# A change to a kernel

A Trainium2 kernel in raw Bass. Each change is traced through the code before it is run; then its result is given, and at the end why.

## The inputs

From the reference program:

~~~python
kernel_name = 'mk_flamingo_gated_d1_seqx_r4_b8c6f4'
~~~

The reference program's inputs, by name, type and shape:

~~~text
x: float32 [128, 128, 256]
ctx_1024: float32 [128, 128, 256]
g_xattn: float32 [1]
g_ffn: float32 [1]
L0_xattn_Wq: float32 [256, 256]
L0_xattn_bq: float32 [256]
L0_xattn_Wk: float32 [256, 256]
L0_xattn_bk: float32 [256]
L0_xattn_Wv: float32 [256, 256]
L0_xattn_bv: float32 [256]
L0_xattn_Wo: float32 [256, 256]
L0_xattn_bo: float32 [256]
L0_ffn_w_gate: float32 [1024, 256]
L0_ffn_w_up: float32 [1024, 256]
L0_ffn_w_down: float32 [256, 1024]
~~~

## The kernel

This version passes the check below. Parts that the changes do not touch are left out, as marked.

~~~python
import concourse.bass as bass
from concourse import mybir
from contextlib import ExitStack
F32 = mybir.dt.float32
F32R = mybir.dt.float32r
F16 = mybir.dt.float16
BF16 = mybir.dt.bfloat16
ALU = mybir.AluOpType
ACT = mybir.ActivationFunctionType
AX = mybir.AxisListType
P = 128
BANK = 512
HI, LO = 0, 1
# ... lines 14 to 20 left out
def flamingo_block(nc, x, ctx_in, g_x, g_f, wq, bq, wk, bk, wv, bv, wo, bo, w_gate, w_up, w_down, out):
    N_SEQ, T, D = x.shape
    INNER = w_gate.shape[0]
    HEADS, HD = 16, D // 16
    DC = D // P
    IC = INNER // P
    HPC = P // HD
    VW = 32
    HALF = INNER // 2
    PAIRS = N_SEQ // 2
    assert T == P and DC == 2 and HALF == BANK and PAIRS > 6
    SCALE = float(HD) ** -0.5
    es = ExitStack()
    with es:
        def sb(name, shape, dt=F32):
            return es.enter_context(nc.sbuf_tensor(name, shape, dt))
        def sem(name):
            return es.enter_context(nc.semaphore(name))
        psum = es.enter_context(nc.psum_tensor("psum", [P, 8 * BANK], F32))
        def bank(b, n=1):
            return psum[:, b * BANK:(b + n) * BANK]
        ident = sb("ident", [P, P])
# ... lines 43 to 48 left out
        w_t = [sb(f"w_t{n}", [P, 2, DC, D], F32R) for n in range(4)]
# ... lines 50 to 55 left out
        bq_c = sb("bq_c", [P, DC])
        bk_c = sb("bk_c", [P, DC])
        bv_c = sb("bv_c", [P, DC])
        bv_b = sb("bv_b", [P, DC, P])
        bo_b = sb("bo_b", [P, D])
        bo_eff = sb("bo_eff", [P, D])
        gates = sb("gates", [P, 2])
        tgates = sb("tgates", [P, 2])
        wabs = sb("wabs", [P, 3])
        wmean = sb("wmean", [P, 3])
        wscale = sb("wscale", [P, 3])
        cst = sb("cst", [P, 4])
# ... lines 68 to 77 stand in the diff
        k_blk = sb("k_blk", [P, 2, DC, 2, HPC, P], F32R)
        v_sb = sb("v_sb", [P, 2, HEADS, VW])
        prob = sb("prob", [P, HEADS, P])
        prob_t = sb("prob_t", [P, HEADS, P])
        o_raw = sb("o_raw", [P, 4 * P])
        o_n = sb("o_n", [P, D])
        o_t = sb("o_t", [P, 2, DC, P], F32R)
        row_max = sb("row_max", [P, HEADS])
        row_rcp = sb("row_rcp", [P, HEADS])
        x1 = sb("x1", [P, 2, D])
# ... lines 88 to 108 left out
        w_hi = sem("w_hi")
        w_lo = sem("w_lo")
# ... lines 111 to 120 left out
        with nc.Block() as block:
# ... lines 122 to 131 left out
            def _(act):
                with nc.allow_non_contiguous_dma(reason="a few hundred bias values"):
                    for dst, src in ((bq_c, bq), (bk_c, bk), (bv_c, bv)):
                        act.dma_start(dst[:, :], src.rearrange("(c p) -> p c", p=P)).then_inc(b_in, 16)
                act.dma_start(bo_b[:, :], bo.rearrange("(a d) -> a d", a=1).to_broadcast((P, D))).then_inc(b_in, 16)
                for n, g in enumerate((g_x, g_f)):
                    act.dma_start(gates[:, n:n + 1], g.rearrange("(a d) -> a d", a=1).to_broadcast((P, 1))).then_inc(b_in, 16)
                act.wait_ge(b_in, 6 * 16)
                nc.scalar.activation(tgates[:, :], gates[:, :], ACT.Tanh).then_inc(tg_done, 1)
# ... lines 141 to 148 stand in the diff
                nc.gpsimd.memset(causal[:, :], 0.0).then_inc(made, 1)
                pool.wait_ge(made, 2)
                nc.gpsimd.affine_select(out=ident[:, :], in_=ones[:, :], compare_op=ALU.is_equal, fill=0.0, base=0,
                                        pattern=[[1, P]], channel_multiplier=-1).then_inc(made, 1)
                pool.wait_ge(made, 3)
                nc.gpsimd.tensor_copy(ident16[:, :], ident[:, :])
                nc.gpsimd.tensor_copy(identb[:, :], ident[:, :])
# ... lines 156 to 165 left out
            def _(pe):
# ... lines 167 to 181 left out
                for n in range(3):
# ... lines 183 to 188 left out
                    for k in range(IC):
                        for c in range(DC):
                            if n < 2:
                                src, at = g_tern[:, n, k * D + c * P:k * D + (c + 1) * P], c * INNER + k * P
                            else:
                                src, at = g_tern[:, n, c * INNER + k * P:c * INNER + (k + 1) * P], k * D + c * P
                            last = nc.tensor.transpose(dst[:, at:at + P], src, ident16[:, :])
                    last.then_inc(g_tr, 1)
            @block.vector
            def _(dve):
                steps = [0]
                def link(ins):
                    steps[0] += 1
# ... lines 202 to 207 stand in the diff
                    nc.vector.tensor_reduce(out=wabs[:, n:n + 1], in_=g_nat[:, n, :], axis=AX.X, op=ALU.add,
                                            apply_absolute_value=True).then_inc(abs_done, 1)
# ... lines 210 to 220 stand in the diff
                nc.vector.scalar_tensor_tensor(out=bo_eff[:, :], in0=bo_b[:, :], scalar=tgates[:, 0:1],
                                               in1=bank(4)[:, 0:D], op0=ALU.mult, op1=ALU.add)
                dve.wait_ge(abs_mm, 1)
                link(nc.vector.tensor_scalar(wmean[:, :], bank(5)[:, 0:3], 1.0 / (INNER * D), QUANT_MIN, ALU.mult, ALU.max))
                link(nc.vector.reciprocal(wscale[:, :], wmean[:, :]))
                link(nc.vector.tensor_scalar(cst[:, 0:1], wmean[:, 0:1], 0.5 / QMAX, None, ALU.mult))
                link(nc.vector.tensor_scalar(cst[:, 1:2], cst[:, 0:1], wmean[:, 1:2], 1.0 / QMAX, ALU.mult, ALU.mult))
                link(nc.vector.tensor_scalar(cst[:, 2:3], wmean[:, 2:3], tgates[:, 1:2], 1.0 / QMAX, ALU.mult, ALU.mult))
                for n in range(3):
                    v = g_nat[:, n, :]
                    link(nc.vector.tensor_scalar(v, v, wscale[:, n:n + 1], 1.0, ALU.mult, ALU.min))
                    link(nc.vector.tensor_scalar(v, v, -1.0, ROUND32, ALU.max, ALU.add))
                    nc.vector.tensor_scalar(g_tern[:, n, :], v, -ROUND32, None, ALU.add).then_inc(tern, 1)
                for n, dst in enumerate((wg_t, wu_t, wd_t)):
                    dve.wait_ge(g_tr, n + 1)
                    nc.vector.tensor_copy(dst[:, :, :].rearrange("p a b -> p (a b)"),
                                          bank((6, 0, 2)[n], 2).bitcast(F16)).then_inc(g_ev, 1)
# ... lines 238 to 244 stand in the diff
        ln1_sm = sem("ln1_sm")
        ln1_rs = sem("ln1_rs")
        xn_ok = sem("xn_ok")
        xn_tr, xn_hi, xn_lo = sem("xn_tr"), sem("xn_hi"), sem("xn_lo")
        k_mm, k_hi, k_lo = sem("k_mm"), sem("k_hi"), sem("k_lo")
        q_mm, q_hi, q_lo = sem("q_mm"), sem("q_hi"), sem("q_lo")
        v_mm, v_ok = sem("v_mm"), sem("v_ok")
# ... lines 252 to 258 stand in the diff
        pv_mm = [sem("pv_mm0"), sem("pv_mm1")]
        o_ok = sem("o_ok")
        on_tr, on_rc, on_ok = sem("on_tr"), sem("on_rc"), sem("on_ok")
        ot_tr, ot_hi, ot_lo = sem("ot_tr"), sem("ot_hi"), sem("ot_lo")
        xo_mm, x1_ok = sem("xo_mm"), sem("x1_ok")
        ln2_st, ln2_ag, ln2_sm, ln2_rs, xc_ok = sem("ln2_st"), sem("ln2_ag"), sem("ln2_sm"), sem("ln2_rs"), sem("xc_ok")
        xs_1, xs_2, xs_3, xs_4 = sem("xs_1"), sem("xs_2"), sem("xs_3"), sem("xs_4")
        xq_ok, xq_tr, xqt_ok = sem("xq_ok"), sem("xq_tr"), sem("xqt_ok")
# ... lines 267 to 272 left out
        dn_mm, y_ok = sem("dn_mm"), sem("y_ok")
        S_B = [bank(0, 2), bank(2, 2)]
        GATE, UP = bank(4), bank(5)
# ... lines 276 to 282 stand in the diff
        def wait(eng, s, value):
            if not isinstance(value, int) or value > 0:
                eng.wait_ge(s, value)
        held = sem("held")
# ... lines 287 to 295 stand in the diff
                return self.even + (4 - 2 * back)
        def sections(even, first=0, last=0):
            n = even if isinstance(even, int) else None
            got = []
            for s in range(2):
                t = None if n is None else n + s
                got.append(Section(
                    even, s,
                    proj=n is None or n // 2 + 1 < PAIRS,
                    attn=t is None or 0 <= t < N_SEQ,
# ... lines 306 to 312 stand in the diff
                for c in sections(2 * i):
                    body(c)
            with eng.Fori(4, 2 * (PAIRS - 2), 2) as even:
                for c in sections(even):
                    body(c)
            for i in range(PAIRS - 2, PAIRS + 2):
                for c in sections(2 * i):
                    body(c)
        with nc.Block() as block:
# ... lines 322 to 357 stand in the diff
                    sp.wait_ge(y_st[s], 32 * PAIRS)
            @block.tensor
            def _(pe):
                def scores(c, half):
                    if half == 0:
                        pe.wait_ge(q_hi, c.even + 2)
                        pe.wait_ge(q_lo, c.even + 2)
                        pe.wait_ge(kb_ld, c.even * (8 * HPC) + 16 * HPC)
                    wait(pe, p_ok[half], c.tile(1))
                    for b in range(2):
                        dst = S_B[half][:, b * BANK:(b + 1) * BANK]
# ... lines 369 to 372 left out
                        last = nc.tensor.matmul(dst, identb[:, :], causal[:, :], start=False, stop=True)
                    last.then_inc(s_mm[half], 1)
                def probs_t(c, half):
                    pe.wait_ge(s_exp[half], c.tile(0))
                    for n in range(HPC):
                        last = nc.tensor.transpose(S_B[half][:, n * P:(n + 1) * P], prob[:, HPC * half + n, :], ident[:, :])
                    last.then_inc(p_tr[half], 1)
                def values(c, half):
# ... lines 381 to 388 stand in the diff
                        last = nc.tensor.matmul(B6[VW * j:VW * (j + 1), g * P:(g + 1) * P], v_sb[:, c.s, n, :],
                                                prob_t[:, n, :], start=True, stop=True)
                    last.then_inc(pv_mm[half], 1)
                def out_natural(c):
                    pe.wait_ge(o_ok, c.tile(1))
                    for g in range(4):
                        last = nc.tensor.transpose(B6[:, g * P:(g + 1) * P], o_raw[:, g * P:(g + 1) * P], ident[:, :])
                    last.then_inc(on_tr, 1)
                def out_t(c):
                    pe.wait_ge(on_ok, c.tile(1))
                    for ic in range(DC):
                        last = nc.tensor.transpose(OT_PS[:, ic * P:(ic + 1) * P], o_n[:, ic * P:(ic + 1) * P], ident[:, :])
                    last.then_inc(ot_tr, 1)
                def out_proj(c):
                    pe.wait_ge(ot_hi, c.tile(1))
                    pe.wait_ge(ot_lo, c.tile(1))
                    wait(pe, y_ok, c.tile(3))
                    n = 0
                    for ic in range(DC):
                        for a, w in TERMS:
                            last = nc.tensor.matmul(XO_PS, o_t[:, a, ic, :], w_t[3][:, w, ic, :],
                                                    start=n == 0, stop=n == 3 * DC - 1)
                            n += 1
                    last.then_inc(xo_mm, 1)
                def inputs_t(c):
                    if c.s == 0:
                        pe.wait_ge(c_ld, c.even * 16 + 64)
                        src, done = c_in, ctx_tr
# ... lines 417 to 447 stand in the diff
                            for a, w in TERMS:
                                last = nc.tensor.matmul(B7[:, s * D:(s + 1) * D], c_t[:, a, ic, s * P:(s + 1) * P],
                                                        w_t[2][:, w, ic, :], start=n == 0, stop=n == 3 * DC - 1)
                                n += 1
                    last.then_inc(v_mm, 2)
                def gate_up(c, half):
# ... lines 454 to 459 stand in the diff
                        for ic in range(DC):
                            last = nc.tensor.matmul(dst, xq_t[:, ic, :], w[:, ic, half * HALF:(half + 1) * HALF],
                                                    start=ic == 0, stop=ic == DC - 1)
                    last.then_inc(gu_mm[half], 1)
                def hidden_t(c):
                    pe.wait_ge(hq_ok, c.tile(3))
                    for k in range(IC):
                        last = nc.tensor.transpose(T16[:, k * P:(k + 1) * P], hq[:, k * P:(k + 1) * P], ident16[:, :])
                    last.then_inc(h_tr, 1)
                def down(c):
# ... lines 470 to 477 stand in the diff
                def quant_t(c):
                    pe.wait_ge(xq_ok, c.tile(2))
                    wait(pe, h_ok[1], c.tile(3))
                    for ic in range(DC):
                        last = nc.tensor.transpose(XQ16[:, ic * P:(ic + 1) * P], xq[:, ic * P:(ic + 1) * P], ident16[:, :])
                    last.then_inc(xq_tr, 1)
                def body(c):
                    if c.attn:
# ... lines 486 to 530 stand in the diff
                    nc.scalar.copy(prob_t[:, HPC * half:HPC * (half + 1), :].rearrange("p h k -> p (h k)"),
                                   S_B[half]).then_inc(p_ok[half], 1)
                def tanh(c, half):
# ... lines 534 to 536 left out
                    wait(act, gu_ok[half], c.tile(3))
                    nc.scalar.activation(th[:, half, :], GATE, ACT.Tanh, scale=sm[:, c.s, 4:5]).then_inc(th_ok[half], 1)
                def out_t(c):
# ... lines 540 to 565 stand in the diff
                def values(c):
                    act.wait_ge(pv_mm[1], c.tile(0))
                    wait(act, on_tr, c.tile(1))
# ... lines 569 to 574 stand in the diff
                    act.wait_ge(xq_tr, c.tile(2))
                    nc.scalar.activation(xq_t[:, :, :].rearrange("p c t -> p (c t)"), XQ16[:, 0:D], ACT.Copy,
                                         bias=-ROUND16).then_inc(xqt_ok, 1)
                def body(c):
                    if c.ffn:
                        quant_t(c)
# ... lines 581 to 605 stand in the diff
                        project_v(c)
                walk(act, body)
            @block.vector
# ... lines 609 to 623 stand in the diff
                    nc.vector.reciprocal(row_rcp[:, :], on[:, :, HD]).then_inc(on_rc, 1)
                    dve.wait_ge(on_rc, c.tile(1))
                    wait(dve, ot_tr, c.tile(2))
                    nc.vector.tensor_tensor(o_n[:, :].rearrange("p (h d) -> p h d", d=HD), on[:, :, 0:HD],
                                            row_rcp[:, :].unsqueeze(2).to_broadcast((P, HEADS, HD)), ALU.mult).then_inc(on_ok, 1)
                def gated(c, half):
                    dve.wait_ge(th_ok[half], c.tile(2))
                    wait(dve, h_ok[half], c.tile(3))
                    nc.vector.scalar_tensor_tensor(out=gu[:, half, :], in0=th[:, half, :], scalar=1.0, in1=UP,
                                                   op0=ALU.add, op1=ALU.mult).then_inc(gu_ok[half], 1)
                    dve.wait_ge(gu_ok[half], c.tile(2))
                    wait(dve, hq_ok, c.tile(3))
                    nc.vector.tensor_tensor(h[:, half, :], gu[:, half, :], GATE, ALU.mult).then_inc(h_ok[half], 1)
                def out_t(c):
# ... lines 638 to 653 stand in the diff
                    hold(dve)
                    nc.vector.bn_aggr(out=mv2[:, :], in_=st2[:, :]).then_inc(ln2_ag, 1)
                    dve.wait_ge(ln2_ag, c.tile(1))
                    wait(dve, xc_ok, c.tile(2))
                    nc.vector.tensor_scalar(ln2[:, 1:2], mv2[:, 1:2], LN_EPS, None, ALU.add)
                    nc.vector.tensor_scalar(ln2[:, 0:1], mv2[:, 0:1], -1.0, None, ALU.mult).then_inc(ln2_sm, 1)
                def row_scales(c):
# ... lines 661 to 671 left out
                    nc.vector.tensor_scalar(sm[:, t, 3:4], sm[:, t, 2:3], ln2[:, 2:3], QMAX, ALU.mult, ALU.mult).then_inc(xs_4, 1)
                def hidden_scales(c):
                    t = c.s
                    nc.vector.tensor_scalar(sm[:, t, 5:6], sm[:, t, 1:2], sm[:, t, 1:2], cst[:, 1:2], ALU.mult, ALU.mult).then_inc(hs_0, 1)
# ... lines 676 to 680 left out
                    nc.vector.tensor_scalar(sm[:, t, 7:8], sm[:, t, 6:7], sm[:, t, 5:6], QUANT_MIN, ALU.mult, ALU.max).then_inc(hs_2, 1)
                    dve.wait_ge(hs_2, c.tile(2))
                    nc.vector.reciprocal(sm[:, t, 8:9], sm[:, t, 7:8]).then_inc(hs_3, 1)
# ... lines 684 to 696 stand in the diff
                    dve.wait_ge(hs_5, c.tile(3))
                    wait(dve, y_st[t], c.even * 16 + (32 * c.s - 64))
                    nc.vector.scalar_tensor_tensor(out=y[:, t, :], in0=DOWN, scalar=sm[:, t, 10:11], in1=x1[:, t, :],
                                                   op0=ALU.mult, op1=ALU.add).then_inc(y_ok, 1)
                def first_norm(c):
                    dve.wait_ge(x_ld, c.even * 16 + 64)
                    wait(dve, xn_ok, c.pair(1))
                    for s in range(2):
                        nc.vector.bn_stats(out=st1[:, s, :], in_=x_in[:, s, :]).then_inc(ln1_st, 1)
                    dve.wait_ge(ln1_st, c.pair(0))
                    hold(dve)
                    for s in range(2):
                        nc.vector.bn_aggr(out=mv1[:, s, :], in_=st1[:, s, :]).then_inc(ln1_ag, 1)
                    dve.wait_ge(ln1_ag, c.pair(0))
                    nc.vector.tensor_scalar(ln1[:, :, 0], mv1[:, :, 0], -1.0, None, ALU.mult)
                    nc.vector.tensor_scalar(ln1[:, :, 1], mv1[:, :, 1], LN_EPS, None, ALU.add).then_inc(ln1_sm, 2)
# ... lines 713 to 750 stand in the diff
                        nc.gpsimd.tensor_tensor(ln1[:, s, 2:3], ln1[:, s, 1:2], minus_half[:, :], ALU.pow).then_inc(ln1_rs, 1)
                    pool.wait_ge(ln1_rs, c.pair(0))
                    wait(pool, xn_tr, c.pair(1))
                    hold(pool)
                    for s in range(2):
                        nc.gpsimd.tensor_scalar(xn[:, s, :], x_in[:, s, :], ln1[:, s, 0:1], ln1[:, s, 2:3],
                                                ALU.add, ALU.mult).then_inc(xn_ok, 1)
                def centre(c):
                    t = 1 - c.s
                    pool.wait_ge(ln2_sm, c.tile(1))
                    wait(pool, xs_4, c.tile(2))
# ... lines 762 to 764 left out
                def quantise(c):
                    t = 1 - c.s
                    pool.wait_ge(xs_4, c.tile(1))
                    wait(pool, xq_tr, c.tile(2))
                    hold(pool)
                    nc.gpsimd.tensor_scalar(xq[:, :], xc[:, :], sm[:, t, 3:4], ROUND16, ALU.mult, ALU.add).then_inc(xq_ok, 1)
                def quantise_hidden(c):
                    pool.wait_ge(hs_4, c.tile(2))
                    wait(pool, h_tr, c.tile(3))
                    hold(pool)
                    nc.gpsimd.tensor_scalar(hq[:, :], h[:, :, :].rearrange("p a b -> p (a b)"), sm[:, c.s, 9:10], ROUND16,
                                            ALU.mult, ALU.add).then_inc(hq_ok, 1)
                def split(whole, parts, hi_ok, lo_ok, c):
                    hi, lo = parts
# ... lines 779 to 813 stand in the diff
def kernel(**inputs):
    import numpy as np
# ... lines 816 to 827 left out
~~~

## The check

Each version is built for the chip and then run in the instruction-level simulator with its race detector on. The run must end, and the outputs must be finite and agree with the reference within bounds. A version can fail by a data race, a semaphore race, a deadlock, NaN or inf, wrong values, a read of memory that it has not written, or a refusal by the build. The simulator fills memory that was never written with NaN and refuses most reads of bytes that still belong to an earlier tile.

## Change 1, to the kernel above

~~~diff
--- before.py
+++ after.py
@@ -68,10 +68,13 @@
         x_in = sb("x_in", [P, 2, D])
         c_in = sb("c_in", [P, 2, D])
         xb = sb("xb", [P, 2, D])
+        x_res = sb("x_res", [P, 2, D])
         xn = sb("xn", [P, 2, D])
+        x_f = sb("x_f", [P, DC * 2 * P])
         xn_t = sb("xn_t", [P, 2, DC, 2 * P], F32R)
         c_f = sb("c_f", [P, DC * 2 * P])
         c_t = sb("c_t", [P, 2, DC, 2 * P], F32R)
+        q_f = sb("q_f", [P, DC * 2 * P])
         q_t = sb("q_t", [P, 2, DC, 2, P], F32R)
         k_f = sb("k_f", [P, DC * 2 * P])
         k_t = sb("k_t", [P, 2, DC, 2, P], F32R)
@@ -141,8 +144,8 @@
                 act.wait_ge(tg_done, 1)
                 for n in range(4):
                     act.wait_ge(w_tr, n + 1)
-                    nc.scalar.activation(w_t[n][:, HI].rearrange("p c o -> p (c o)"), bank(n), ACT.Copy if n < 3 else ACT.Identity,
-                                         scale=1.0 if n < 3 else tgates[:, 0:1]).then_inc(w_hi, 1)
+                    nc.scalar.activation(w_t[n][:, HI].rearrange("p c o -> p (c o)"), bank(n), ACT.Identity,
+                                         scale=(SCALE, 1.0, 1.0, tgates[:, 0:1])[n]).then_inc(w_hi, 1)
             @block.gpsimd
             def _(pool):
                 nc.gpsimd.memset(ones[:, :], 1.0).then_inc(made, 1)
@@ -202,6 +205,7 @@
                     ins.then_inc(dset, 1)
                     dve.wait_ge(dset, steps[0])
                 dve.wait_ge(b_in, 6 * 16)
+                link(nc.vector.tensor_scalar(bq_c[:, :], bq_c[:, :], SCALE, None, ALU.mult))
                 nc.vector.tensor_copy(bv_b[:, :, :], bv_c[:, :].unsqueeze(2).to_broadcast((P, DC, P))).then_inc(bvb_done, 1)
                 for n in range(3):
                     dve.wait_ge(g_in[n], 16)
@@ -210,11 +214,8 @@
                 for n in range(4):
                     dve.wait_ge(w_hi, n + 1)
                     lo, hi = (w_t[n][:, part].rearrange("p c o -> p (c o)") for part in (LO, HI))
-                    if n < 3:
-                        nc.vector.tensor_tensor(lo, bank(n), hi.bitcast(F32), ALU.subtract).then_inc(w_lo, 1)
-                    else:
-                        nc.vector.scalar_tensor_tensor(out=lo, in0=bank(n), scalar=tgates[:, 0:1], in1=hi.bitcast(F32),
-                                                       op0=ALU.mult, op1=ALU.subtract).then_inc(w_lo, 1)
+                    nc.vector.scalar_tensor_tensor(out=lo, in0=bank(n), scalar=(SCALE, 1.0, 1.0, tgates[:, 0:1])[n],
+                                                   in1=hi.bitcast(F32), op0=ALU.mult, op1=ALU.subtract).then_inc(w_lo, 1)
                 nc.vector.tensor_scalar(wo_f[:, :, :].rearrange("p c o -> p (c o)"), bank(3), tgates[:, 0:1], None,
                                         ALU.mult).then_inc(wof_done, 1)
                 dve.wait_ge(bo_mm, 1)
@@ -238,7 +239,8 @@
                 dve.wait_ge(g_ev, 3)
         x_ld, c_ld, kb_ld = sem("x_ld"), sem("c_ld"), sem("kb_ld")
         y_st = [sem("y_st0"), sem("y_st1")]
-        ctx_cp, k_cp = sem("ctx_cp"), sem("k_cp")
+        ctx_cp, k_cp, xn_cp, q_cp = sem("ctx_cp"), sem("k_cp"), sem("xn_cp"), sem("q_cp")
+        res_ok = sem("res_ok")
         ctx_tr, ctx_hi, ctx_lo = sem("ctx_tr"), sem("ctx_hi"), sem("ctx_lo")
         ln1_st = sem("ln1_st")
         ln1_ag = sem("ln1_ag")
@@ -252,7 +254,7 @@
         xb_ok = sem("xb_ok")
         s_mm = [sem("s_mm0"), sem("s_mm1")]
         s_max = [sem("s_max0"), sem("s_max1")]
-        s_sub = [sem("s_sub0"), sem("s_sub1")]
+        s_sub = sem("s_sub")
         s_exp = [sem("s_exp0"), sem("s_exp1")]
         p_tr = [sem("p_tr0"), sem("p_tr1")]
         p_ok = [sem("p_ok0"), sem("p_ok1")]
@@ -276,7 +278,7 @@
         DOWN = bank(7)[:, 0:D]
         XQ16 = bank(4).bitcast(F16)
         T16 = bank(5).bitcast(F16)
-        B6, B7 = bank(6), bank(7)
+        IN_T, B6, B7 = bank(4), bank(6), bank(7)
         OT_PS, XO_PS = bank(6)[:, 0:D], bank(7)[:, D:2 * D]
         X_V = x.rearrange("(n s) t d -> n t s d", s=2)
         C_V = ctx_in.rearrange("(n s) t d -> n t s d", s=2)
@@ -287,9 +289,9 @@
         def hold(eng):
             eng.sem_inc(held, 1)
         class Section:
-            def __init__(self, even, s, proj=True, attn=True, outp=True, ffn=True, down=True, more_ctx=True):
+            def __init__(self, even, s, proj=True, attn=True, outp=True, ffn=True, down=True, more=True):
                 self.even, self.s = even, s
-                self.proj, self.attn, self.outp, self.ffn, self.down, self.more_ctx = proj, attn, outp, ffn, down, more_ctx
+                self.proj, self.attn, self.outp, self.ffn, self.down, self.more = proj, attn, outp, ffn, down, more
             def tile(self, back):
                 return self.even + (self.s + 1 - back)
             def pair(self, back):
@@ -306,7 +308,7 @@
                     outp=t is None or 1 <= t <= N_SEQ,
                     ffn=t is None or 2 <= t < N_SEQ + 2,
                     down=t is None or 3 <= t < N_SEQ + 3,
-                    more_ctx=n is None or n // 2 + 2 < PAIRS))
+                    more=n is None or n // 2 + 2 < PAIRS))
             return got
         def walk(eng, body):
             for i in (-1, 0, 1):
@@ -322,36 +324,41 @@
             @block.sync
             def _(sp):
                 def load_x(c):
-                    wait(sp, xn_ok, c.pair(1))
-                    wait(sp, xb_ok, c.pair(1))
-                    sp.dma_start(x_in[:, :, :], X_V[pair_at(c, 1)]).then_inc(x_ld, 32)
+                    wait(sp, xn_ok, c.pair(0))
+                    hold(sp)
+                    wait(sp, xb_ok, c.pair(0))
+                    hold(sp)
+                    sp.dma_start(x_in[:, :, :], X_V[c.even // 2 + 2]).then_inc(x_ld, 32)
                 def load_ctx(c):
                     wait(sp, ctx_tr, c.pair(0))
-                    sp.dma_start(c_in[:, :, :], C_V[pair_at(c, 2)]).then_inc(c_ld, 32)
-                def pair_at(c, ahead):
-                    return c.even // 2 + ahead if isinstance(c.even, int) else c.even // 2 + ahead
+                    hold(sp)
+                    sp.dma_start(c_in[:, :, :], C_V[c.even // 2 + 2]).then_inc(c_ld, 32)
                 def spread_k(c):
                     wait(sp, k_hi, c.pair(0))
+                    hold(sp)
                     wait(sp, k_lo, c.pair(0))
+                    hold(sp)
                     wait(sp, s_mm[1], c.even + 2)
+                    hold(sp)
                     for g in range(HPC):
                         rows = slice(HD * g, HD * (g + 1))
                         sp.dma_start(k_blk[rows, :, :, :, g, :].rearrange("p a c s k -> p (a c s) k").bitcast(F32),
                                      k_t[rows, :, :, :, :].rearrange("p a c s k -> p (a c s) k").bitcast(F32)).then_inc(kb_ld, 16)
                 def store(c):
                     wait(sp, y_ok, c.tile(3))
+                    hold(sp)
                     tile = c.even + (c.s - 3)
                     sp.dma_start(out[tile], y[:, 1 - c.s, :]).then_inc(y_st[1 - c.s], 32)
                 def body(c):
-                    if c.s == 0:
-                        if c.more_ctx:
-                            load_ctx(c)
-                        if c.proj:
-                            load_x(c)
-                    elif c.proj:
+                    if c.s == 0 and c.more:
+                        load_ctx(c)
+                    if c.s == 1 and c.proj:
                         spread_k(c)
                     if c.down:
                         store(c)
+                    if c.s == 1 and c.more:
+                        load_x(c)
+                sp.dma_start(x_in[:, :, :], X_V[0]).then_inc(x_ld, 32)
                 sp.dma_start(c_in[:, :, :], C_V[0]).then_inc(c_ld, 32)
                 walk(sp, body)
                 for s in range(2):
@@ -381,8 +388,7 @@
                     if half == 0:
                         pe.wait_ge(v_ok, c.even + 2)
                         if c.proj:
-                            for read in ((ctx_cp,) if c.s == 0 else (xn_hi, xn_lo)):
-                                pe.wait_ge(read, c.pair(0))
+                            pe.wait_ge(k_cp if c.s == 0 else q_cp, c.pair(0))
                     pe.wait_ge(p_ok[half], c.tile(0))
                     for n in range(HPC * half, HPC * (half + 1)):
                         g, j = n // 4, n % 4
@@ -417,31 +423,31 @@
                     else:
                         pe.wait_ge(xn_ok, c.pair(0))
                         src, done = xn, xn_tr
-                    if c.outp:
-                        pe.wait_ge(on_ok, c.tile(1))
+                    if c.ffn:
+                        pe.wait_ge(xqt_ok, c.tile(2))
                     for ic in range(DC):
                         for s in range(2):
                             at = ic * 2 * P + s * P
-                            last = nc.tensor.transpose(B6[:, at:at + P], src[:, s, ic * P:(ic + 1) * P], ident[:, :])
+                            last = nc.tensor.transpose(IN_T[:, at:at + P], src[:, s, ic * P:(ic + 1) * P], ident[:, :])
                     last.then_inc(done, 2)
                 def project_qk(c):
                     src, n_w, done = (c_t, 1, k_mm) if c.s == 0 else (xn_t, 0, q_mm)
                     for s_ in (ctx_hi, ctx_lo) if c.s == 0 else (xn_hi, xn_lo):
                         pe.wait_ge(s_, c.pair(0))
                     if c.outp:
-                        pe.wait_ge(x1_ok, c.tile(1))
+                        pe.wait_ge(ot_lo, c.tile(1))
                     for oc in range(DC):
                         n = 0
                         for ic in range(DC):
                             for a, w in TERMS:
-                                last = nc.tensor.matmul(B7[:, oc * 2 * P:(oc + 1) * 2 * P],
+                                last = nc.tensor.matmul(B6[:, oc * 2 * P:(oc + 1) * 2 * P],
                                                         w_t[n_w][:, w, ic, oc * P:(oc + 1) * P], src[:, a, ic, :],
                                                         start=n == 0, stop=n == 3 * DC - 1)
                                 n += 1
                     last.then_inc(done, 2)
                 def project_v(c):
-                    pe.wait_ge(q_hi, c.pair(0))
-                    pe.wait_ge(q_lo, c.pair(0))
+                    if c.outp:
+                        pe.wait_ge(x1_ok, c.tile(1))
                     for s in range(2):
                         n = 0
                         for ic in range(DC):
@@ -454,6 +460,8 @@
                     if half == 0:
                         pe.wait_ge(xqt_ok, c.tile(2))
                         wait(pe, ht_ok, c.tile(3))
+                        if c.proj:
+                            pe.wait_ge(ctx_cp if c.s == 0 else xn_cp, c.pair(0))
                     else:
                         pe.wait_ge(h_ok[0], c.tile(2))
                     for dst, w in ((GATE, wg_t), (UP, wu_t)):
@@ -470,8 +478,8 @@
                     pe.wait_ge(ht_ok, c.tile(3))
                     if c.s == 0 and c.attn:
                         pe.wait_ge(v_ok, c.even + 2)
-                    elif c.s == 1 and c.proj:
-                        pe.wait_ge(k_cp, c.pair(0))
+                    elif c.s == 1:
+                        pe.wait_ge(x1_ok, c.tile(2))
                     for k in range(IC):
                         last = nc.tensor.matmul(DOWN, h_t[:, k * P:(k + 1) * P], wd_t[:, k, :], start=k == 0, stop=k == IC - 1)
                     last.then_inc(dn_mm, 1)
@@ -486,45 +494,49 @@
                         scores(c, 0)
                     if c.ffn:
                         quant_t(c)
+                    if c.outp:
+                        out_natural(c)
                     if c.down:
                         hidden_t(c)
-                    if c.outp:
-                        out_natural(c)
                     if c.attn:
                         scores(c, 1)
+                    if c.proj:
+                        inputs_t(c)
+                    if c.outp:
+                        out_t(c)
+                    if c.attn:
+                        probs_t(c, 0)
                     if c.down:
                         down(c)
-                    if c.outp:
-                        out_t(c)
                     if c.ffn:
                         gate_up(c, 0)
-                    if c.attn:
-                        probs_t(c, 0)
                     if c.outp:
                         out_proj(c)
                     if c.proj:
-                        inputs_t(c)
+                        project_qk(c)
+                    if c.ffn:
+                        gate_up(c, 1)
                     if c.attn:
                         values(c, 0)
-                    if c.ffn:
-                        gate_up(c, 1)
-                    if c.proj and c.s == 1:
-                        project_qk(c)
-                    if c.attn:
                         probs_t(c, 1)
-                    if c.proj and c.s == 0:
-                        project_qk(c)
-                    if c.attn:
-                        values(c, 1)
                     if c.proj and c.s == 1:
                         project_v(c)
+                    if c.attn:
+                        values(c, 1)
                 walk(pe, body)
             @block.scalar
             def _(act):
-                def exp(c, half):
-                    act.wait_ge(s_sub[half], c.tile(0))
-                    v = prob[:, HPC * half:HPC * (half + 1), :]
-                    nc.scalar.activation(v, v, ACT.Exp, scale=SCALE).then_inc(s_exp[half], 1)
+                def exp(c):
+                    act.wait_ge(s_sub, c.tile(0))
+                    v = prob[:, 0:HPC, :]
+                    nc.scalar.activation(v, v, ACT.Exp).then_inc(s_exp[0], 1)
+                def exp_heads(c):
+                    act.wait_ge(s_max[1], c.tile(0))
+                    wait(act, p_tr[1], c.tile(1))
+                    for n in range(HPC):
+                        last = nc.scalar.activation(prob[:, HPC + n, :], S_B[1][:, n * P:(n + 1) * P], ACT.Exp,
+                                                    bias=row_max[:, HPC + n:HPC + n + 1])
+                    last.then_inc(s_exp[1], 1)
                 def probs_out(c, half):
                     act.wait_ge(p_tr[half], c.tile(0))
                     wait(act, pv_mm[half], c.tile(1))
@@ -540,26 +552,21 @@
                     act.wait_ge(ot_tr, c.tile(1))
                     nc.scalar.copy(o_t[:, HI].rearrange("p c q -> p (c q)"), OT_PS).then_inc(ot_hi, 1)
                 def inputs_t(c):
-                    if c.s == 0:
-                        act.wait_ge(ctx_tr, c.pair(0))
-                        wait(act, ctx_lo, c.pair(1))
-                        nc.scalar.copy(c_f[:, :], B6).then_inc(ctx_cp, 2)
-                    else:
-                        act.wait_ge(xn_tr, c.pair(0))
-                        nc.scalar.copy(xn_t[:, HI].rearrange("p c q -> p (c q)"), B6).then_inc(xn_hi, 2)
+                    read, dst, free, done = (ctx_tr, c_f, ctx_lo, ctx_cp) if c.s == 0 else (xn_tr, x_f, xn_lo, xn_cp)
+                    act.wait_ge(read, c.pair(0))
+                    wait(act, free, c.pair(1))
+                    nc.scalar.copy(dst[:, :], IN_T).then_inc(done, 2)
                 def project_qk(c):
-                    if c.s == 0:
-                        act.wait_ge(k_mm, c.pair(0))
-                        wait(act, k_lo, c.pair(1))
-                    else:
-                        act.wait_ge(q_mm, c.pair(0))
+                    read, dst, bias, free, done = (k_mm, k_f, bk_c, k_lo, k_cp) if c.s == 0 else (q_mm, q_f, bq_c, q_lo, q_cp)
+                    act.wait_ge(read, c.pair(0))
+                    wait(act, free, c.pair(1))
                     for oc in range(DC):
                         cols = slice(oc * 2 * P, (oc + 1) * 2 * P)
-                        if c.s == 0:
-                            nc.scalar.activation(k_f[:, cols], B7[:, cols], ACT.Identity, bias=bk_c[:, oc:oc + 1]).then_inc(k_cp, 1)
-                        else:
-                            nc.scalar.activation(q_t[:, HI, oc].rearrange("p s t -> p (s t)"), B7[:, cols],
-                                                 ACT.Identity, bias=bq_c[:, oc:oc + 1]).then_inc(q_hi, 1)
+                        nc.scalar.activation(dst[:, cols], B6[:, cols], ACT.Identity, bias=bias[:, oc:oc + 1]).then_inc(done, 1)
+                def keep_residual(c):
+                    act.wait_ge(xb_ok, c.even + (2 if c.s == 0 else 3))
+                    wait(act, x1_ok, c.tile(1))
+                    nc.scalar.copy(x_res[:, 1 - c.s, :], xb[:, 1 - c.s, :]).then_inc(res_ok, 1)
                 def hidden_t(c):
                     act.wait_ge(h_tr, c.tile(3))
                     nc.scalar.activation(h_t[:, :], T16, ACT.Copy, bias=-ROUND16).then_inc(ht_ok, 1)
@@ -569,6 +576,7 @@
                     nc.scalar.copy(o_raw[:, :], B6).then_inc(o_ok, 1)
                 def project_v(c):
                     act.wait_ge(v_mm, c.pair(0))
+                    wait(act, pv_mm[1], c.tile(0))
                     nc.scalar.copy(v_sb[:, :, :, 0:HD].rearrange("p s h d -> p (s h) d"),
                                    B7.rearrange("p (a d) -> p a d", d=HD)).then_inc(v_ok, 2)
                 def quant_t(c):
@@ -581,25 +589,25 @@
                     if c.down:
                         hidden_t(c)
                     if c.attn:
-                        exp(c, 0)
+                        exp(c)
+                    if c.proj:
+                        inputs_t(c)
                     if c.outp:
                         out_t(c)
+                    if c.attn:
+                        exp_heads(c)
                     if c.ffn:
                         tanh(c, 0)
                     if c.attn:
                         probs_out(c, 0)
                     if c.proj:
-                        inputs_t(c)
-                    if c.attn:
-                        exp(c, 1)
+                        project_qk(c)
                     if c.ffn:
                         tanh(c, 1)
-                    if c.proj and c.s == 1:
-                        project_qk(c)
                     if c.attn:
                         probs_out(c, 1)
-                    if c.proj and c.s == 0:
-                        project_qk(c)
+                    if (c.s == 0 and c.attn) or (c.s == 1 and c.proj):
+                        keep_residual(c)
                     if c.attn:
                         values(c)
                     if c.proj and c.s == 1:
@@ -609,15 +617,16 @@
             def _(dve):
                 def top(c, half):
                     dve.wait_ge(s_mm[half], c.tile(0))
+                    if half == 1:
+                        wait(dve, s_exp[1], c.tile(1))
                     nc.vector.tensor_reduce(out=row_max[:, HPC * half:HPC * (half + 1)],
                                             in_=S_B[half].rearrange("p (h k) -> p h k", k=P), axis=AX.X,
-                                            op=ALU.max).then_inc(s_max[half], 1)
-                def shift(c, half):
-                    dve.wait_ge(s_max[half], c.tile(0))
-                    wait(dve, p_tr[half], c.tile(1))
-                    nc.vector.tensor_tensor(prob[:, HPC * half:HPC * (half + 1), :], S_B[half].rearrange("p (h k) -> p h k", k=P),
-                                            row_max[:, HPC * half:HPC * (half + 1)].unsqueeze(2).to_broadcast((P, HPC, P)),
-                                            ALU.subtract).then_inc(s_sub[half], 1)
+                                            op=ALU.max, negate=True).then_inc(s_max[half], 1)
+                def shift(c):
+                    dve.wait_ge(s_max[0], c.tile(0))
+                    wait(dve, p_tr[0], c.tile(1))
+                    nc.vector.tensor_tensor(prob[:, 0:HPC, :], S_B[0].rearrange("p (h k) -> p h k", k=P),
+                                            row_max[:, 0:HPC].unsqueeze(2).to_broadcast((P, HPC, P)), ALU.add).then_inc(s_sub, 1)
                 def out_natural(c):
                     dve.wait_ge(on_tr, c.tile(1))
                     on = B6.rearrange("p (h w) -> p h w", w=VW)
@@ -638,16 +647,12 @@
                     dve.wait_ge(ot_hi, c.tile(1))
                     nc.vector.tensor_tensor(o_t[:, LO].rearrange("p c q -> p (c q)"), OT_PS,
                                             o_t[:, HI].rearrange("p c q -> p (c q)").bitcast(F32), ALU.subtract).then_inc(ot_lo, 1)
-                def inputs_t(c):
-                    dve.wait_ge(xn_hi, c.pair(0))
-                    nc.vector.tensor_tensor(xn_t[:, LO].rearrange("p c q -> p (c q)"), B6,
-                                            xn_t[:, HI].rearrange("p c q -> p (c q)").bitcast(F32), ALU.subtract).then_inc(xn_lo, 2)
                 def residual(c):
                     t = 1 - c.s
                     dve.wait_ge(xo_mm, c.tile(1))
-                    dve.wait_ge(xb_ok, c.tile(1))
+                    dve.wait_ge(res_ok, c.tile(1))
                     wait(dve, y_ok, c.tile(3))
-                    nc.vector.tensor_tensor(x1[:, t, :], XO_PS, xb[:, t, :], ALU.add).then_inc(x1_ok, 1)
+                    nc.vector.tensor_tensor(x1[:, t, :], XO_PS, x_res[:, t, :], ALU.add).then_inc(x1_ok, 1)
                     dve.wait_ge(x1_ok, c.tile(1))
                     nc.vector.bn_stats(out=st2[:, :], in_=x1[:, t, :]).then_inc(ln2_st, 1)
                     dve.wait_ge(ln2_st, c.tile(1))
@@ -684,13 +689,6 @@
                     dve.wait_ge(hs_3, c.tile(2))
                     nc.vector.tensor_scalar(sm[:, t, 10:11], sm[:, t, 7:8], cst[:, 2:3], None, ALU.mult).then_inc(hs_5, 1)
                     nc.vector.tensor_scalar(sm[:, t, 9:10], sm[:, t, 8:9], sm[:, t, 5:6], QMAX, ALU.mult, ALU.mult).then_inc(hs_4, 1)
-                def project_qk(c):
-                    dve.wait_ge(q_hi, c.pair(0))
-                    for oc in range(DC):
-                        nc.vector.scalar_tensor_tensor(out=q_t[:, LO, oc].rearrange("p s t -> p (s t)"),
-                                                       in0=B7[:, oc * 2 * P:(oc + 1) * 2 * P], scalar=bq_c[:, oc:oc + 1],
-                                                       in1=q_t[:, HI, oc].rearrange("p s t -> p (s t)").bitcast(F32),
-                                                       op0=ALU.add, op1=ALU.subtract).then_inc(q_lo, 1)
                 def result(c):
                     t = 1 - c.s
                     dve.wait_ge(dn_mm, c.tile(3))
@@ -713,38 +711,35 @@
                 def body(c):
                     if c.attn:
                         top(c, 0)
-                        shift(c, 0)
+                        shift(c)
                     if c.outp:
                         out_natural(c)
-                    if c.proj and c.s == 1:
-                        first_norm(c)
                     if c.attn:
                         top(c, 1)
+                    if c.outp:
+                        out_t(c)
                     if c.down:
                         result(c)
-                    if c.outp:
-                        out_t(c)
-                    if c.attn:
-                        shift(c, 1)
+                    if c.proj and c.s == 0:
+                        first_norm(c)
                     if c.ffn:
                         gated(c, 0)
                     if c.outp:
                         residual(c)
-                    if c.proj and c.s == 1:
-                        inputs_t(c)
                     if c.ffn:
                         gated(c, 1)
                     if c.outp:
                         row_scales(c)
-                    if c.proj and c.s == 1:
-                        project_qk(c)
                     if c.ffn:
                         hidden_scales(c)
                 walk(dve, body)
             @block.gpsimd
             def _(pool):
-                def add_bias(c, pair_slot):
-                    nc.gpsimd.tensor_tensor(xb[:, pair_slot, :], x_in[:, pair_slot, :], bo_eff[:, :], ALU.add).then_inc(xb_ok, 1)
+                def add_bias(c):
+                    pool.wait_ge(x_ld, c.even * 16 + 64)
+                    wait(pool, res_ok, c.even + 2)
+                    for s in range(2):
+                        nc.gpsimd.tensor_tensor(xb[:, s, :], x_in[:, s, :], bo_eff[:, :], ALU.add).then_inc(xb_ok, 1)
                 def first_norm(c):
                     pool.wait_ge(ln1_sm, c.pair(0))
                     for s in range(2):
@@ -779,35 +774,41 @@
                     nc.gpsimd.tensor_scalar(hi, whole, 1.0, 0.0, ALU.mult, ALU.add).then_inc(hi_ok, 2)
                     pool.wait_ge(hi_ok, c.pair(0))
                     nc.gpsimd.tensor_tensor(lo, whole, hi.bitcast(F32), ALU.subtract).then_inc(lo_ok, 2)
-                def split_ctx(c):
-                    pool.wait_ge(ctx_cp, c.pair(0))
-                    wait(pool, v_mm, c.pair(1))
+                def split_inputs(c):
+                    if c.s == 0:
+                        pool.wait_ge(ctx_cp, c.pair(0))
+                        wait(pool, v_mm, c.pair(1))
+                        whole, dst, hi_ok, lo_ok = c_f, c_t, ctx_hi, ctx_lo
+                    else:
+                        pool.wait_ge(xn_cp, c.pair(0))
+                        whole, dst, hi_ok, lo_ok = x_f, xn_t, xn_hi, xn_lo
                     hold(pool)
-                    split(c_f[:, :], [c_t[:, n].rearrange("p c q -> p (c q)") for n in (HI, LO)], ctx_hi, ctx_lo, c)
-                def split_k(c):
-                    pool.wait_ge(k_cp, c.pair(0))
-                    wait(pool, kb_ld, c.even * (8 * HPC) + 16 * HPC)
+                    split(whole[:, :], [dst[:, n].rearrange("p c q -> p (c q)") for n in (HI, LO)], hi_ok, lo_ok, c)
+                def split_qk(c):
+                    if c.s == 0:
+                        pool.wait_ge(k_cp, c.pair(0))
+                        wait(pool, kb_ld, c.even * (8 * HPC) + 16 * HPC)
+                        whole, dst, hi_ok, lo_ok = k_f, k_t, k_hi, k_lo
+                    else:
+                        pool.wait_ge(q_cp, c.pair(0))
+                        whole, dst, hi_ok, lo_ok = q_f, q_t, q_hi, q_lo
                     hold(pool)
-                    split(k_f[:, :], [k_t[:, n].rearrange("p c s q -> p (c s q)") for n in (HI, LO)], k_hi, k_lo, c)
+                    split(whole[:, :], [dst[:, n].rearrange("p c s q -> p (c s q)") for n in (HI, LO)], hi_ok, lo_ok, c)
                 def body(c):
+                    if c.proj:
+                        split_inputs(c)
+                    if c.proj and c.s == 0:
+                        first_norm(c)
                     if c.proj and c.s == 1:
-                        first_norm(c)
-                    if c.proj and c.s == 0:
-                        split_ctx(c)
+                        add_bias(c)
                     if c.outp:
                         centre(c)
-                    if c.s == 0 and c.attn:
-                        wait(pool, x1_ok, c.tile(1))
-                        add_bias(c, 1)
-                    if c.proj and c.s == 1:
-                        wait(pool, x1_ok, c.tile(1))
-                        add_bias(c, 0)
+                    if c.proj:
+                        split_qk(c)
                     if c.outp:
                         quantise(c)
                     if c.ffn:
                         quantise_hidden(c)
-                    if c.proj and c.s == 0:
-                        split_k(c)
                 walk(pool, body)
 _INS = ['x', 'ctx_1024', 'g_xattn', 'g_ffn', 'L0_xattn_Wq', 'L0_xattn_bq', 'L0_xattn_Wk', 'L0_xattn_bk', 'L0_xattn_Wv',
         'L0_xattn_bv', 'L0_xattn_Wo', 'L0_xattn_bo', 'L0_ffn_w_gate', 'L0_ffn_w_up', 'L0_ffn_w_down']
~~~

### Trace

1. Hunks in order.
- New SBUF: `x_res`, `x_f`, `q_f`, 2 KiB per partition each.
- Setup: SCALE goes into `w_t[0]` HI and LO and into `bq_c`.
- Semaphores: `xn_cp`, `q_cp`, `res_ok` are new, and `s_sub` becomes single. `IN_T` is bank 4.
- SP: `load_x` moves to s=1, two pairs ahead, plus an initial load. `load_ctx` and `spread_k` gain holds.
- PE: input transposes go to bank 4, q/k projection to bank 6, v stays in bank 7. The waits in `values`, `gate_up` and `down` change, and the body is reordered.
- ACT: `exp_heads` reads S_B[1] with a bias. Inputs and q/k are copied to f32 buffers. `keep_residual` is new.
- DVE: `top` negates, `shift` serves half 0 only, and the input and q splits are gone. `first_norm` moves to s=0.
- Pool: `split_inputs` and `split_qk` cover both sides, and `add_bias` does both slots.

2. Numbers. `tile(b)` = even+s+1-b and `pair(b)` = even+4-2b. HD is 16, HPC is 8. Let t = even+s: attention handles tile t, output projection t-1, ffn t-2, down t-3. Projection in pair `even` prepares pair even+2.

3. Does x arrive with the right count? The initial DMA gives x_ld=32, and even=-2 waits -32+64=32. At (-2,1) `load_x` waits xn_ok>=2 and xb_ok>=2, then loads X_V[1], and even=0 waits 64. Both readers in Pool are covered. DVE's bn_stats is covered through ln1_sm before xn_ok. `more` stops at pair PAIRS-1. `c_ld` follows the same count, guarded by ctx_tr. No two x_ld DMAs are in flight together.

4. Residual chain. (-2,1): `add_bias` skips res_ok>=0, xb_ok becomes 2. ACT waits xb_ok>=1, copies slot 0 (tile 0), res_ok=1. (0,0): waits xb_ok>=2, copies slot 1 (tile 1), res_ok=2. (0,1): `add_bias` waits res_ok>=2, so both old slots have been read. ACT then waits xb_ok>=3 and x1_ok>=1 and copies tile 2. `residual` at (0,1) reads `x_res[:, 0]` under res_ok>=1, which is tile 0. At (2,0) it reads slot 1 under res_ok>=2, and ACT overwrites that slot only after x1_ok>=2. Last trip: s=0 runs while attn holds, s=1 while proj holds, giving 2*PAIRS copies for as many tiles. The slots agree.

5. Bank 4. Quant_t writes XQ16 after h_ok[1] at tile(3), and ACT reads it. `inputs_t` then waits xqt_ok. `gate_up(0)` waits ctx_cp or xn_cp. What of sections with no ffn, t=-2..1? At (-2,1) PE reaches `inputs_t` after its own `project_qk` waited ctx_hi, which Pool raises only after ctx_cp. At (0,0) the wait on xn_hi plays that part. ACT's tanh and DVE's GATE read are separated by th_ok and gu_ok.

6. Bank 6. Order: out_natural (o_ok), out_t (on_ok), project_qk (ot_lo), values (k_cp or q_cp). `ot_lo` follows ot_hi, so both readers are finished. Without outp, does q at (-2,1) overwrite k while ACT reads it? PE waits xn_hi. Pool's `split_inputs` at (-2,1) comes after its `split_qk` at (-2,0), which waited k_cp>=2. At (0,0) ctx_hi comes after Pool's q_cp wait. When proj is false, out_proj has already waited ot_hi and ot_lo.

7. Bank 7. `down` must follow the previous residual's read. s=1 waits x1_ok tile(2)=t-1, exactly that count. s=0 waits v_ok, and project_v waited x1_ok before writing. At t=N_SEQ (s=0, no attn) no such wait exists. However, hidden_t waited hq_ok, which needs hs_4, issued on DVE after residual and result of t-1. The same chain protects t=N_SEQ+2. `out_proj` waits y_ok tile(3), so DOWN is read. At t=2 that is skipped; its ot_hi wait comes from ACT after `project_v`, and the Trainium skill's TensorE page gives ACT strict FIFO. `values(0)` in (0,0) had waited v_ok>=2 for the first pair. The accumulation groups in bank 7 run one after another, so clearing bits costs nothing.

8. Score banks. `exp_heads` reads banks 2-3 after s_max[1], and DVE reads them no more. probs_t(1) waits s_exp[1]. row_max's second half is rewritten only after s_exp[1] tile(1). The prob half waits p_tr[1]. Half 0 keeps s_max, s_sub, s_exp. With `negate=True`, ADD and `bias=row_max` both subtract the maximum, and SCALE=0.25 is already in q. The mask is no longer multiplied by 0.25, which only strengthens it. Its fill value is in left-out lines.

9. New f32 copies. x_f waits xn_lo, q_f waits q_lo, each pair(1). xn_t is rewritten after xn_cp, and ACT had waited q_mm of the previous pair earlier. q_t is rewritten after q_cp of (even,1), whose matmuls follow both scores of that section. c_t waits v_mm. Split views are 512 columns in the order c, s, q on both sides. q_hi and q_lo rise by 2 per pair, as scores expects. ACT project_v also waits pv_mm[1] tile(0)=even+2 before v_sb.

10. k spreading. (-2,1) waits k_hi and k_lo >=2, eight DMAs give kb_ld=128, and (0,0) waits 0+128. s_mm[1]>=even+2 is the second tile's scores, so k_blk is free.

11. Is there a cycle?
- PE `project_qk` needs Pool's split, which is first in Pool's section and needs only ctx_cp/xn_cp and old counts.
- ACT inputs_t precedes ACT out_t, as on PE.
- DVE result precedes residual, matching down before out_proj. gate_up(1) needs h_ok[0], which needs tanh(0), issued before ACT's project_qk wait.
- DVE first_norm at (even,0) needs a load issued at (even-2,1), whose xb_ok needs res_ok from (even-2,0).
- Pool centre needs ln2_sm, and residual needs res_ok two sections old. PE's project_v wait on x1_ok follows its own out_proj.
- SP's store waits y_ok of its own section and load_x follows it, with nothing in that section needing the new load. Nothing closes.

12. Setup. `link` on bq_c follows b_in>=96, and the only printed readers are in the second block. LO equals bank times the same scalar minus HI. GpSimd touches only SBUF in the new operations. The 6 KiB growth is small.

13. The riskiest new access is PE's write of bank 7 in `down` beside DVE's residual read, closed by `pe.wait_ge(x1_ok, c.tile(2))` at s=1 and by v_ok or hq_ok at s=0. Remaining doubt lies in the left-out lines and in whether the build accepts `negate=True`. The forecast is a pass.

Verdict before the run: it passes the check (chance of passing: 84 in 100).

### Result

The version passed the check.

## Why change 1 passed

A near version failed with a data race:

~~~text
RaceCondition: Single-core race (core 0)
WRITE(v_sb) without proper synchronization with prior op READ(v_sb) which is PE instruction #256, but this WRITE is only synchronized with PE instructions through #255.
Prior Instruction I-648 :  PE Matmult wait:S[p_ok1]>=2 out=[dt.float32@psum_set+3328:[[4096, 32], [1, 128]]] in=[dt.float32@prob_t_set+1024:[[2048, 128], [1, 128]], dt.float32@v_sb_set+768:[[1024, 128], [1, 32]]] start_tensor_calc=True stop_tensor_calc=True tile_size=(128, 32) tile_position=(0, 0) 
Current Instruction I-1883 : ACT TensorCopy out=[dt.float32@v_sb_set:[[1024, 128], [32, 32], [1, 16]]] in=[dt.float32@psum_set+3584:[[4096, 128], [1, 512]]]  update:S[v_ok]+=2
~~~

From that version to this one:

~~~diff
--- before.py
+++ after.py
@@ -577,4 +577,5 @@
                 def project_v(c):
                     act.wait_ge(v_mm, c.pair(0))
+                    wait(act, pv_mm[1], c.tile(0))
                     nc.scalar.copy(v_sb[:, :, :, 0:HD].rearrange("p s h d -> p (s h) d"),
                                    B7.rearrange("p (a d) -> p a d", d=HD)).then_inc(v_ok, 2)
@@ -608,8 +609,8 @@
                     if (c.s == 0 and c.attn) or (c.s == 1 and c.proj):
                         keep_residual(c)
+                    if c.attn:
+                        values(c)
                     if c.proj and c.s == 1:
                         project_v(c)
-                    if c.attn:
-                        values(c)
                 walk(act, body)
             @block.vector
~~~

The easiest place to break is the new V written into `v_sb` while PE still reads the old V. In the old PE body, `values(c, 1)` came before `project_v(c)`, so ACT's `act.wait_ge(v_mm, c.pair(0))` also covered those reads. The change issues `project_v(c)` first, so `v_mm` says nothing of the `values(c, 1)` behind it.

The near version's message shows this. I-648 waits `S[p_ok1]>=2` and reads `v_sb_set+768`, which is slot 1, head 8 (512 + 8 * 32), the first matmul of `values(c, 1)` at (0,1). It is PE #256, and ACT's write I-1883 is ordered only through #255, likely the last matmul carrying `v_mm`.

This version adds `wait(act, pv_mm[1], c.tile(0))`. At (0,1) it asks for 2, which `values(c, 1)` raises after its last read. ACT's `values(c)` also stands ahead of `project_v(c)` and waits for the same count, so either difference appears to suffice alone (not run separately). At (-2,1) the value is 0 and nothing is skipped that matters, since no V has been read yet.

No cycle follows: `values(c, 1)` needs `p_ok[1]`, which ACT raises earlier in its body. The rule, from the message, is that a wait covers only PE instructions up to the one that increments.

On a chip. No chip run of this version is shown, and a pass in the simulator leaves that open.

The trace in hindsight. Step 9 closed the decisive place with "ACT project_v also waits pv_mm[1] tile(0)=even+2 before v_sb", and the count is right at s=1. It did not say that `v_mm` no longer covers the reads of `values(c, 1)`, because PE now issues `project_v(c)` before `values(c, 1)`. Step 13 ranked bank 7 in `down` as the riskiest access instead; its counts hold too. The result settles the doubts over `negate=True` and the lines left out, as far as this check goes. The mask's fill value in step 8 rested on left-out lines.

To carry over. When a producer's matmuls are moved ahead of the last readers of the buffer that its result will overwrite, check that the overwriting copy is still ordered after those readers, for example by a wait on their own semaphore, since the producer's semaphore no longer covers them.
